# A change to a kernel

A Trainium2 kernel in raw Bass. Each change is traced through the code before it is run; then its result is given, and at the end why.

## The inputs

From the reference program:

~~~python
kernel_name = 'mk_sandwich_d1_jaxref_r8_4d51bd'
~~~

The reference program's inputs, by name, type and shape:

~~~text
L0_attn_x: float32 [4, 512, 128]
L0_attn_Wq: float32 [128, 128]
L0_attn_Wk: float32 [128, 128]
L0_attn_Wv: float32 [128, 128]
L0_attn_Wo: float32 [128, 128]
L0_ffn_w_ln1: float32 [128]
L0_ffn_Wq: float32 [128, 1024]
L0_ffn_Wkva: float32 [128, 48]
L0_ffn_Wkvb: float32 [16, 512]
L0_ffn_Wo: float32 [1024, 128]
L0_ffn_w_ln2: float32 [128]
L0_ffn_Wgate: float32 [128, 8]
L0_ffn_expert_bias: float32 [8]
L0_ffn_Wg: float32 [8, 128, 64]
L0_ffn_Wu: float32 [8, 128, 64]
L0_ffn_Wd: float32 [8, 64, 128]
L0_ffn_sWg: float32 [1, 128, 64]
L0_ffn_sWu: float32 [1, 128, 64]
L0_ffn_sWd: float32 [1, 64, 128]
~~~

## The kernel

This version passes the check below. Parts that the changes do not touch are left out, as marked.

~~~python
from contextlib import ExitStack
import concourse.bass as bass
from concourse import mybir
F32 = mybir.dt.float32
F32R = mybir.dt.float32r
BF16 = mybir.dt.bfloat16
ALU = mybir.AluOpType
ACT = mybir.ActivationFunctionType
AX = mybir.AxisListType
P = 128
B, T, C = 4, 512, 128
NT = T // P
H = 16
G, HG = 4, 4
D1 = C // H
NOPE, ROPE, LAT = 32, 32, 16
D2 = NOPE + ROPE
DK2 = LAT + ROPE
E, I = 8, 64
EPS = 1e-5
MROW = 96
TWO_ONES = 1.0 + 0x3F80 / 2.0 ** 23
NEG = -1e30
FILLS = 11
VALUES_AT = ((1, 0), (1, 1), (1, 2), (2, 0))
UNITS = 10
PHASES = ((1, 0), (1, 1), (1, 2), (2, 0), (1, 3), (2, 1), (2, 2), (2, 3))
NG = G * len(PHASES)
LAYER = [PHASES[n // G][0] for n in range(NG)]
SEQ = [PHASES[n // G][1] for n in range(NG)]
# ... lines 31 to 33 left out
def beside():
# ... lines 35 to 37 left out
    def row(b, *stages):
        out = []
        for (n, h), name, part in stages:
            out.append((n, h, name, b, part))
            if name in ("o1y", "lnb", "route"):
                out.append((*divmod(HG * n + h + 1, HG), name + "2", b, part))
        return out
    def experts(b, n, tight):
# ... lines 46 to 51 left out
        return row(b, *((divmod(k + s, HG), name, part) for s, (name, part) in zip(slots, order)))
# ... lines 53 to 62 left out
    plan += [(part // HG, part % HG, "clear2", 0, part) for part in range(G + 1)]
# ... lines 64 to 131 left out
for _, _, _stage, _b, _part in BESIDE:
    if _stage in ("shared", "pairA"):
        GATED_BEFORE[_stage, _b, _part] = _u
        _u = BANK0[_stage, _b, _part] + 1
QTILE = {}
for _, _, _stage, _b, _part in BESIDE:
    if _stage in ("qabs", "ropeB"):
        QTILE[_stage, _b, _part] = len(QTILE)
SCALE_OF, TURN_ORDER, _k = {}, {}, 0
for _, _, _stage, _b, _ in BESIDE:
    if _stage in ("ln1", "o1y2", "lna2", "o2y", "y3"):
        _k += 1
        SCALE_OF[{"ln1": "ln1n", "o1y2": "lna", "lna2": "lnb", "o2y": "rms2", "y3": "fin"}[_stage], _b] = _k
        _k += _stage == "lna2"
    if _stage in ("ln1n", "lnb", "rms2"):
        TURN_ORDER[_stage, _b] = len(TURN_ORDER)
ONT_AFTER, _k = {}, 0
for _, _, _stage, _b, _ in BESIDE:
    if _stage in ("o1T", "o2T"):
        _k += TAKES[_stage][0]
        ONT_AFTER[_stage, _b] = _k
def block_program(nc, x, wqkv, wo1, wkva, wq_nope, wq_rope, wkvb, wo2, ln1w, ln2w, wgate, gbias, wgu, wgu_s, wd,
                  wd_s, ident, masks, rope1, ropek, ropeq, rank, expert_rows, out):
    with ExitStack() as ctx:
        def sb(name, shape, dt=F32):
            return ctx.enter_context(nc.sbuf_tensor(name, shape, dt))
        def sem(name):
            return ctx.enter_context(nc.semaphore(name))
        wqkv_sb = sb("wqkv_sb", [P, 5, C])
        wo1_sb = sb("wo1_sb", [P, C])
        wkva_sb = sb("wkva_sb", [P, 2, P])
        wqr_sb = sb("wqr_sb", [P, 2, 4, P])
        wabs_sb = sb("wabs_sb", [P, 2, P])
        wco_sb = sb("wco_sb", [P, 2, C])
        ln1w_sb = sb("ln1w_sb", [P, 1])
        ln2w_sb = sb("ln2w_sb", [P, 1])
        wgate_sb = sb("wgate_sb", [P, E])
        gbias_sb = sb("gbias_sb", [P, E])
# ... lines 170 to 175 stand in the diff
        rank_sb = sb("rank_sb", [P, NT, E])
        erow = sb("erow", [P, 4, P], F32R)
        half = sb("half", [P, NT])
        xs = [sb(f"x{b}", [P, NT, C]) for b in range(B)]
        xn = sb("xn", [P, NT, C])
        y_b = sb("y_b", [P, NT, C])
        stats = sb("stats", [P, NT, 6])
        mv = [sb(f"mv{k}", [P, NT, 2]) for k in range(4)]
        ve = [sb(f"ve{k}", [P, NT]) for k in range(4)]
        rstd = [sb(f"rstd{k}", [P, NT]) for k in range(4)]
        nmean = [sb(f"nmean{k}", [P, NT]) if k != 2 else None for k in range(4)]
        sq = sb("sq", [P, NT])
        rstd_xn, nmean_xn = sb("rstd_xn", [P, NT]), sb("nmean_xn", [P, NT])
        sums = sb("sums", [P, NT])
        xT2 = sb("xT2", [P, T])
        terms = sb("terms", [P, 2, 2, T])
        whole = sb("whole", [P, 2, T])
        vc = sb("vc", [P, NT, C])
        QS1 = sb("QS1", [P, H, T], BF16)
        KS1 = sb("KS1", [P, H, T], BF16)
        V1 = sb("V1", [P, NT, H, 32])
        QC = sb("QC", [P, 2, 2, T], F32R)
        QS2 = sb("QS2", [P, H, T], F32R)
        K1 = sb("K1", [P, 2, T], F32R)
        K2 = sb("K2", [P, 2, T], F32R)
        V2 = sb("V2", [P, 2, NT, 32])
        NM = sb("NM", [P, NT, H])
# ... lines 203 to 209 stand in the diff
        rec = sb("rec", [P, NT, HG])
        ON1 = sb("ON1", [P, NT, H * D1])
        ONT = sb("ONT", [P, 2, T])
        CT = sb("CT", [P, T], F32R)[:]
        pa_flat = PA[:].rearrange("p a t -> p (a t)")[:, 8 * T:16 * T]
        pc_flat = PC[:].rearrange("p a b t -> p (a b t)")
        wqn_sb = pa_flat[0:NOPE, 0:H * C].rearrange("d (h c) -> d h c", h=H)
        wo2_sb = pa_flat[0:NOPE, H * C:2 * H * C].rearrange("d (h c) -> d h c", h=H)
        masks_sb = pc_flat[:, 0:2 * P].rearrange("p (a b) -> p a b", a=2)
        erow_sb = pc_flat[:, 2 * T:3 * T].rearrange("p (a b) -> p a b", a=4)
        wkvb_sb = pc_flat[0:NOPE, 3 * T:3 * T + H * LAT].rearrange("d (h r) -> d h r", h=H)
        wco_t = pc_flat[:, 3 * T + H * LAT:3 * T + 2 * H * LAT].rearrange("p (a b) -> p a b", a=2)
        q_flat = QS1[:].rearrange("p a t -> p (a t)").bitcast(F32)
        HH = q_flat[:, 0:5 * T].rearrange("p (n t) -> p n t", t=T)
        sg = q_flat[:, 5 * T:7 * T].rearrange("p (n t) -> p n t", t=T)
        xT3 = q_flat[:, 7 * T:8 * T]
        k_flat = KS1[:].rearrange("p a t -> p (a t)").bitcast(F32)
        y_c = k_flat[:, 0:T].rearrange("p (t c) -> p t c", t=NT)
        gs = k_flat[:, 2 * T:3 * T]
        wgu_sb = k_flat[:, 4 * T:6 * T].rearrange("p (k a i) -> p k a i", k=4, a=2)
        wd_sb = k_flat[:, 6 * T:7 * T].rearrange("p (k c) -> p k c", k=4)
        wgus_sb = k_flat[:, 7 * T:7 * T + 2 * I].rearrange("p (a i) -> p a i", a=2)
        wds_sb = k_flat[0:I, 7 * T + 2 * I:7 * T + 2 * I + C]
        gates = k_flat[:, 7 * T + 2 * I + C:7 * T + 2 * I + C + 7 * NT * E].rearrange("p (k t e) -> p k t e", k=7, t=NT)
        lg, probs, eq, key, s1, s2, comb = (gates[:, k] for k in range(7))
        mx = k_flat[:, 8 * T - NT:8 * T]
        room1 = sb("room1", [P, 4 * T])
        qp = room1[:, 0:3 * T // 2].bitcast(BF16).rearrange("p (a t) -> p a t", a=3)
        kp = room1[:, 3 * T // 2:3 * T].bitcast(BF16).rearrange("p (a t) -> p a t", a=3)
        xT1 = room1[:, 3 * T:4 * T]
        ON2 = room1[:, 0:2 * T].rearrange("p (t c) -> p t c", t=NT)
        hres = [sb("hres0", [P, NT, C])[:], room1[:, 3 * T:4 * T].rearrange("p (t c) -> p t c", t=NT),
                room1[:, 2 * T:3 * T].rearrange("p (t c) -> p t c", t=NT),
                k_flat[:, T:2 * T].rearrange("p (t c) -> p t c", t=NT)]
        scr_q = nc.dram_tensor("scr_q", [B, 3, P, T], BF16, kind="Internal")
        scr_k = nc.dram_tensor("scr_k", [B, 5, P, T], BF16, kind="Internal")
        scr_2 = nc.dram_tensor("scr_2", [B, 6, 2, P, T], F32, kind="Internal")
        ps = ctx.enter_context(nc.psum_tensor("ps", [P, 8, T], F32))
# ... lines 248 to 253 left out
        score_fill, fill_read = sem("score_fill"), sem("fill_read")
        rec_ready = sem("rec_ready")
        m_step, m_copied = sem("m_step"), sem("m_copied")
        m_stacked = [sem(f"m_stacked{g}") for g in range(G)]
# ... lines 258 to 275 left out
        gate_in, gate_exp, comb_ready, ct_high, ct_low = (sem("gate_in"), sem("gate_exp"), sem("comb_ready"),
                                                          sem("ct_high"), sem("ct_low"))
        tanh_ready, gated, h_ready = sem("tanh_ready"), sem("gated"), sem("h_ready")
        out_ready, out_sent = sem("out_ready"), sem("out_sent")
        FIRST_LOADS = ((ident_sb[:], ident[:]), (masks_sb, masks[:]))
        QKV_LOADS = ((wqkv_sb[:], wqkv[:]), (rope1_sb[:], rope1[:]))
        LOADS = ((wqn_sb, wq_nope[:]), (wo2_sb, wo2[:]), (wkvb_sb, wkvb[:]), (erow_sb, expert_rows[:]),
                 (wo1_sb[:], wo1[:]), (ln1w_sb[:], ln1w[:]), (wkva_sb[:], wkva[:]), (wqr_sb[:], wq_rope[:]),
                 (ropek_sb[:], ropek[:]), (ropeq_sb[:], ropeq[:]), (ln2w_sb[:], ln2w[:]),
                 (wgate_sb[:], wgate[:]), (gbias_sb[:], gbias[:]), (rank_sb[:], rank[:]))
        LATE_LOADS = ((wgu_sb, wgu[:]), (wgus_sb, wgu_s[:]), (wd_sb, wd[:]), (wds_sb, wd_s[:]))
        STORED1 = 16 * 8
        ALL_FIRST, ALL_QKV, ALL_LOADED = 16 * len(FIRST_LOADS), 16 * len(QKV_LOADS), 16 * len(LOADS)
        STACK_ZEROS, CONSTS, EROW, WCO = 1, 2, 3, 4
        HALF, QUERY_ZEROS, V1_ONES, LAYER2 = 1, 2, 3, 3 + G + 5
        def was_read(u):
            return bank_read[BANK[u]], USE[u] + 1
        def stream(engine_main, stages):
            for n in range(-3, LAST + 1):
                for hh in range(HG):
                    if n >= -2:
                        engine_main(n, hh)
                    for m, h, stage, b, part in BESIDE:
                        if (m, h) == (n, hh) and stage in stages:
                            stages[stage](b, part)
        block = ctx.enter_context(nc.Block())
        @block.sync
        def _(sp):
            x_seq = x.rearrange("(b n p) c -> b p n c", b=B, p=P)
            out_seq = out.rearrange("(b n p) c -> b p n c", b=B, p=P)
            sp.dma_start(xs[0][:], x_seq[0]).then_inc(x0_loaded, 16)
            for dst, src in FIRST_LOADS:
                sp.dma_start(dst, src).then_inc(loaded_first, 16)
            for dst, src in QKV_LOADS:
                sp.dma_start(dst, src).then_inc(loaded_qkv, 16)
            for dst, src in LOADS:
                sp.dma_start(dst, src).then_inc(loaded, 16)
            def turnmax(m, _):
                g = m % G
# ... lines 315 to 324 stand in the diff
                        sp.dma_start(xs[k][:], x_seq[k]).then_inc(x_loaded, 16)
            def store1(b, _):
                for a, ready in enumerate((high1, middle1, low1)):
                    sp.wait_ge(ready, 2 * (b + 1))
                    sp.dma_start(scr_q[b, a], qp[:, a, :]).then_inc(stored1, 16)
                    sp.dma_start(scr_k[b, a], kp[:, a, :]).then_inc(stored1, 16)
                    if a < 2:
                        sp.dma_start(scr_k[b, 3 + a], kp[:, a, :]).then_inc(stored1, 16)
            def load1(b, g):
                sp.wait_ge(stored1, STORED1 * (b + 1))
                if b == 0:
                    sp.wait_ge(consts_ready, CONSTS)
                    sp.wait_ge(cleared, QUERY_ZEROS)
                else:
                    sp.wait_ge(st_ready, UNITS * (first_group(1, b - 1) + g + 1))
                heads = slice(HG * g, HG * g + HG)
                q_parts = scr_q[b].rearrange("a (d h) t -> (a d) h t", h=H)[:, heads, :]
                k_parts = scr_k[b, 0:3].rearrange("a (d h) t -> (a d) h t", h=H)[:, heads, :]
                sp.dma_start(QS1[0:72, heads, :], bass.AP(q_parts.tensor, q_parts.offset, [[0, 3], *q_parts.ap]))\
                  .then_inc(stack1_in[g], 16)
                sp.dma_start(KS1[0:72, heads, :], bass.AP(k_parts.tensor, k_parts.offset, [[P * T, 3], *k_parts.ap]))\
                  .then_inc(stack1_in[g], 16)
            def store2(stage):
                def _(b, part):
                    c = QTILE[stage, b, part]
                    sp.wait_ge(q_low, c + 1)
                    tile = part if stage == "qabs" else 2 + part
                    sp.dma_start(scr_2[b, tile].rearrange("a p t -> p a t"), QC[:, c % 2, :, :].bitcast(F32))\
                      .then_inc(q_stored[c % 2], 16)
                return _
            def load2(b, g):
                tiles = [QTILE["qabs", b, 0], QTILE["qabs", b, 1], QTILE["ropeB", b, g]]
                for k in range(2):
                    sp.wait_ge(q_stored[k], 16 * max([c // 2 + 1 for c in tiles if c % 2 == k] + [1]))
                if b == 0:
                    sp.wait_ge(cleared, LAYER2)
                else:
                    sp.wait_ge(st_ready, UNITS * (first_group(2, b - 1) + g + 1))
                heads = slice(HG * g, HG * g + HG)
                for a in range(2):
                    for t in range(2):
                        sp.dma_start(QS2[DK2 * a + 8 * t:DK2 * a + 8 * t + 8, heads, :].bitcast(F32),
                                     scr_2[b, t, a].rearrange("(r h) t -> r h t", h=H)[:, heads, :])\
                          .then_inc(stack2_in[g], 16)
                    sp.dma_start(QS2[DK2 * a + LAT:DK2 * a + DK2, heads, :].bitcast(F32),
                                 scr_2[b, 2 + g, a].rearrange("(h d) t -> d h t", h=HG)).then_inc(stack2_in[g], 16)
            def experts_in(b, _):
                sp.wait_ge(st_ready, UNITS * (first_group(1, B - 1) + G))
                for dst, src in LATE_LOADS:
                    sp.dma_start(dst, src).then_inc(loaded_late, 16)
            def fin(b, _):
                sp.wait_ge(out_ready, b + 1)
                sp.dma_start(out_seq[b], xs[b][:]).then_inc(out_sent, 16)
            stream(lambda n, hh: None, dict(turnmax=turnmax, ln1=ln1, store1=store1, load1=load1, qabs=store2("qabs"), ropeB=store2("ropeB"),
                              load2=load2, experts_in=experts_in, fin=fin))
# ... lines 380 to 392 stand in the diff
                h = HG * (n % G) + hh
                f = n * FILLS + fills_of(hh)[0] + i
# ... lines 395 to 404 stand in the diff
                if LAYER[n] == 1:
                    pe.matmul(dst, KS1[:, h, q0:q0 + P], QS1[:, h, q0:T], start=True, stop=False)
                else:
                    for keys in (K1, K2):
                        pe.matmul(dst, keys[:, SEQ[n] % 2, q0:q0 + P], QS2[:, h, q0:T], start=(keys is K1), stop=False)
                return pe.matmul(dst[:, 0:P], identb[:], maskb[:, 1, :], start=False, stop=True)
            def scores_for_exp(n, hh, i):
                h = HG * (n % G) + hh
                u = n * UNITS + 5 * (hh // 2) + 2 * (hh % 2) + i
                if hh == 0 and i == 0:
                    pe.wait_ge(m_stacked[n % G], 16 * (n // G + 1))
                if u >= 3:
                    pe.wait_ge(exp_done, u - 2)
                bank = ps[:, ST0 + u % 3, :]
                tiles = (((0, T, h, 0),), ((0, 3 * P, h, 1), (3 * P, T, h, 3)), ((0, 256, h - 1, 2), (256, T, h, 2)))[i]
                for lo, hi, head, j in tiles:
                    mm = scores_t(bank[:, lo:hi], n, head, j)
                mm.then_inc(st_ready, 1)
            def values(n, j):
                if j == 0:
                    pe.wait_ge(exp_done, UNITS * (n + 1))
                    if n:
                        pe.wait_ge(on_ready, n)
                    if n % G == 0:
                        pe.wait_ge(v1_ready if LAYER[n] == 1 else v2_ready, SEQ[n] + 1)
                for hh in range(HG):
                    h = HG * (n % G) + hh
                    slot = h % 8
                    p = (PA[:, slot, 0:T], PA[:, slot, T:T + 3 * P], PC[:, slot // 2, hh % 2, :],
                         PA[:, slot, T + 3 * P:2 * T])[j]
                    v = V1[:, j, h, :] if LAYER[n] == 1 else V2[:, SEQ[n] % 2, j, :]
                    mm = pe.matmul(ps[32 * hh:32 * hh + 32, BK_O, P * j:T], v, p, start=(j == 0), stop=(j == NT - 1),
                                   skip_group_check=True)
                if j == NT - 1:
                    mm.then_inc(pv, 1)
            def turn_out(n):
                pe.wait_ge(ot_ready, n + 1)
                for t in range(NT):
                    mm = pe.transpose(ps[:, BK_O, P * t:P * t + P], OT[:, P * t:P * t + P], ident_sb[:])
                mm.then_inc(o_turned, 1)
            def main(n, hh):
                if hh == 0 and n + 2 < NG:
# ... lines 447 to 449 left out
                    if LAYER[m] == 1:
                        pe.wait_ge(stack1_in[m % G], 32 * (SEQ[m] + 1))
                    else:
                        pe.wait_ge(stack2_in[m % G], 96 * (SEQ[m] + 1))
                        pe.wait_ge(k_low, SEQ[m] + 1)
# ... lines 455 to 463 left out
            def bank(u):
# ... lines 465 to 467 left out
            def turnmax(n, _):
                pe.wait_ge(m_step, MSTEPS[n + 1])
                dst = bank(BANK0["turnmax", n, 0])
                for t in range(NT):
                    if LAYER[n] == 1:
                        mm = pe.transpose(dst[0:3 * HG, :].bitcast(BF16)[:, P * t:P * t + P],
                                          MB[:, t, :, :].rearrange("p a h -> p (a h)"), identb[:])
                    else:
                        mm = pe.transpose(dst[0:2 * HG, P * t:P * t + P],
                                          MF[:, t, :, :].bitcast(F32).rearrange("p a h -> p (a h)"), ident_sb[:])
                mm.then_inc(bank_full, 1)
            def turn_tile(stage):
                def _(b, part):
# ... lines 481 to 484 left out
                    dst = bank(u)
                    for t in range(NT):
                        mm = pe.transpose(dst[:, P * t:P * t + P], xn[:, t, :], ident_sb[:])
                    mm.then_inc(bank_full, 1)
                return _
            def project(u, w, xT, rows=P):
                pe.matmul(bank(u)[0:rows, :], w, xT, start=True, stop=True).then_inc(bank_full, 1)
# ... lines 492 to 500 left out
            def v1(b, _):
                dst = bank(BANK0["v1", b, 0])
                for t in range(NT):
                    mm = pe.matmul(dst[:, P * t:P * t + P], xT1[:, P * t:P * t + P], wqkv_sb[:, 4, :], start=True, stop=True)
                mm.then_inc(bank_full, 1)
            def wprod(b, _):
                u = BANK0["wprod", 0, 0]
                pe.wait_ge(loaded, ALL_LOADED)
                for k, w in enumerate((wqn_sb, wo2_sb)):
                    dst = bank(u + k)
                    for h in range(H):
                        mm = pe.matmul(dst[:, LAT * h:LAT * h + LAT], w[:, h, :], wkvb_sb[:, h, :], start=True, stop=True)
                    mm.then_inc(bank_full, 1)
            def wturn(b, _):
                u = BANK0["wturn", 0, 0]
                pe.wait_ge(*was_read(u - 1))
                dst = bank(u)
                for a in range(2):
                    mm = pe.transpose(dst[:, P * a:P * a + P], wco_t[:, a, :], ident_sb[:])
                mm.then_inc(bank_full, 1)
            def o1T(b, _):
                pe.wait_ge(on_ready, first_group(1, b) + G)
                dst = bank(BANK0["o1T", b, 0])
                for t in range(NT):
                    mm = pe.transpose(dst[:, P * t:P * t + P], ON1[:, t, :], ident_sb[:])
                mm.then_inc(bank_full, 1)
            def outputs(stage, ready, weights):
                def _(b, part):
                    pe.wait_ge(ont_ready, ready(b))
                    dst = bank(BANK0[stage, b, 0])
                    for t in range(NT):
                        for a, w in enumerate(weights):
                            mm = pe.matmul(dst[:, P * t:P * t + P], ONT[:, a, P * t:P * t + P], w, start=(a == 0),
                                           stop=(a == len(weights) - 1))
                    mm.then_inc(bank_full, 1)
# ... lines 536 to 540 left out
            def latv(b, _):
                pe.wait_ge(xT2_ready, b + 1)
                dst = bank(BANK0["latv", b, 0])
                for t in range(NT):
                    mm = pe.matmul(dst[:, LAT * t:LAT * t + LAT], xT2[:, P * t:P * t + P], wkva_sb[:, 0, 0:LAT], start=True,
                                   stop=True)
                mm.then_inc(bank_full, 1)
# ... lines 548 to 554 left out
            def o2T(b, _):
                pe.wait_ge(on_ready, first_group(2, b) + G)
                for a in range(2):
                    dst = bank(BANK0["o2T", b, 0] + a)
                    for t in range(NT):
                        mm = pe.transpose(dst[:, P * t:P * t + P], ON2[:, t, P * a:P * a + P], ident_sb[:])
                    mm.then_inc(bank_full, 1)
            def logit(b, _):
                pe.wait_ge(xT3_ready, b + 1)
                dst = bank(BANK0["logit", b, 0])
                for t in range(NT):
                    mm = pe.matmul(dst[:, E * t:E * t + E], xT3[:, P * t:P * t + P], wgate_sb[:], start=True, stop=True)
                mm.then_inc(bank_full, 1)
# ... lines 568 to 574 left out
            def combT(b, _):
                pe.wait_ge(comb_ready, b + 1)
                dst = bank(BANK0["combT", b, 0])
                for t in range(NT):
                    mm = pe.transpose(dst[0:E, P * t:P * t + P], comb[:, t, :], ident_sb[:])
                mm.then_inc(bank_full, 1)
# ... lines 581 to 583 left out
            def y3(b, _):
# ... lines 585 to 587 left out
                dst = bank(BANK0["y3", b, 0])
                for t in range(NT):
                    pe.matmul(dst[:, P * t:P * t + P], HH[0:I, 4, P * t:P * t + P], wds_sb, start=True, stop=False)
                    for k in range(4):
                        mm = pe.matmul(dst[:, P * t:P * t + P], HH[:, k, P * t:P * t + P], wd_sb[:, k, :], start=False,
                                       stop=(k == 3))
                mm.then_inc(bank_full, 1)
            def y3part(b, part):
                pe.wait_ge(h_ready, 5 * b + part + 1)
                dst = ps[:, BANK[BANK0["y3", b, 0]], :]
                for t in range(NT):
                    h, w = (HH[0:I, 4, P * t:P * t + P], wds_sb) if part == 0 else (HH[:, part - 1, P * t:P * t + P],
                                                                                   wd_sb[:, part - 1, :])
                    mm = pe.matmul(dst[:, P * t:P * t + P], h, w, start=(part == 0 and t == 0), stop=(part == 4),
                                   skip_group_check=True)
                if part == 4:
                    mm.then_inc(bank_full, 1)
            stream(main, dict(
                y3part=y3part, turnmax=turnmax, x1T=turn_tile("x1T"), q1=q1, k1=k1, v1=v1, wprod=wprod, wturn=wturn, o1T=o1T,
                o1y=outputs("o1y", lambda b: ONT_AFTER["o1T", b], [wo1_sb[:]]), x2T=turn_tile("x2T"), kst=kst, latv=latv,
                qabs=qabs, ropeA=ropeA, o2T=o2T,
                o2y=outputs("o2y", lambda b: ONT_AFTER["o2T", b], [wco_sb[:, 0, :], wco_sb[:, 1, :]]),
                x3T=turn_tile("x3T"), logit=logit, shared=shared, pairA=pairA, combT=combT, pairB=pairB, y3=y3))
        @block.scalar
        def _(act):
            def main(n, hh):
                if 0 <= n < NG:
                    h = HG * (n % G) + hh
                    u = n * UNITS + 5 * (hh // 2) + 2 * (hh % 2)
                    scale = (D1 if LAYER[n] == 1 else D2) ** -0.5
                    if hh == 0 and n >= 2:
                        act.wait_ge(pv, n - 1)
                    if n <= 1 and hh == 0:
                        act.wait_ge(consts_ready, WCO if n else CONSTS)
                    for k in range(2):
                        act.wait_ge(st_ready, u + k + 1)
                        act.activation(PA[:, h % 8, T * k:T * k + T], ps[:, ST0 + (u + k) % 3, :], ACT.Exp, scale=scale)\
                           .then_inc(exp_done, 1)
                    if hh % 2:
                        act.wait_ge(st_ready, u + 3)
                        act.activation(PC[:, (h % 8) // 2, :, :].rearrange("p a t -> p (a t)"), ps[:, ST0 + (u + 2) % 3, :],
                                       ACT.Exp, scale=scale).then_inc(exp_done, 1)
                if hh == 2 and 1 <= n <= NG:
                    act.wait_ge(pv, n)
                    if n >= 2:
                        act.wait_ge(o_turned, n - 1)
                    act.activation(OT[:], ps[:, BK_O, :], ACT.Copy).then_inc(ot_ready, 1)
            def full(u):
                act.wait_ge(bank_full, u + 1)
                return ps[:, bank_of(u), :]
            def turnmax(m, _):
                if m >= 2:
# ... lines 640 to 649 stand in the diff
                def _(b, part):
                    src = full(BANK0[stage, b, part])
                    act.activation(dst, src, ACT.Copy, scale=scale).then_inc(ready, 1)
                    act.wait_ge(ready, b + 1)
                    act.sem_inc(bank_read[bank_of(BANK0[stage, b, part])], 1)
                return _
            def parts1(b, _):
                for k, (stage, parts) in enumerate((("q1", qp), ("k1", kp))):
                    j = JOB0[stage, b, 0]
                    act.wait_ge(whole_ready, j + 1)
                    if b and k == 0:
                        act.wait_ge(stored1, STORED1 * b)
                    act.activation(parts[:, 0, :], whole[:, j % 2, :], ACT.Copy).then_inc(high1, 1)
            def parts1b(b, _):
                for k, (stage, parts) in enumerate((("q1", qp), ("k1", kp))):
                    j = JOB0[stage, b, 0]
                    act.wait_ge(rest1, 2 * b + k + 1)
                    act.activation(parts[:, 1, :], terms[:, j % 2, 0, :], ACT.Copy).then_inc(middle1, 1)
            def v1(b, _):
                src = full(BANK0["v1", b, 0])
                if b:
                    act.wait_ge(v1_ready, b)
                act.activation(vc[:].rearrange("p t c -> p (t c)"), src, ACT.Copy).then_inc(vc_ready, 1)
                act.wait_ge(vc_ready, b + 1)
                act.sem_inc(bank_read[bank_of(BANK0["v1", b, 0])], 1)
            def turned(stage):
                def _(b, part):
                    for a in range(TAKES[stage][0]):
                        u = BANK0[stage, b, 0] + a
                        src = full(u)
                        act.activation(ONT[:, a, :], src, ACT.Copy).then_inc(ont_ready, 1)
                        act.wait_ge(ont_ready, ONT_AFTER[stage, b] - TAKES[stage][0] + a + 1)
                        act.sem_inc(bank_read[bank_of(u)], 1)
                return _
            def kst2(b, _):
                j = JOB0["kst", b, 0]
                act.wait_ge(whole_ready, j + 1)
                if b >= 2:
# ... lines 688 to 690 left out
                act.activation(K1[0:2 * DK2, b % 2, :], whole[0:2 * DK2, j % 2, :], ACT.Copy).then_inc(k_high, 1)
            def latv(b, _):
                src = full(BANK0["latv", b, 0])
# ... lines 694 to 697 left out
                act.activation(V2[:, b % 2, :, 0:LAT], src[:, 0:NT * LAT].rearrange("p (t r) -> p t r", t=NT), ACT.Copy)\
# ... lines 699 to 704 left out
            def qabs(b, part):
                c = QTILE["qabs", b, part]
                src = full(BANK0["qabs", b, part])
                slot_sent(c)
                act.activation(QC[:, c % 2, 0, :], src, ACT.Copy).then_inc(q_high, 1)
            def ropeB(b, part):
# ... lines 711 to 713 left out
                act.activation(QC[:, c % 2, 0, :], whole[:, j % 2, :], ACT.Copy).then_inc(q_high, 1)
# ... lines 715 to 717 left out
            def o1y(b, _):
                u = BANK0["o1y", b, 0]
                src = full(u)
                if b:
                    act.wait_ge(x1_ready, b)
                act.activation(y_b[:].rearrange("p t c -> p (t c)"), src, ACT.Copy).then_inc(y_ready, 1)
                act.wait_ge(y_ready, b + 1)
                act.sem_inc(bank_read[bank_of(u)], 1)
            def affine(dst, src, scales, adds):
                for t in range(NT):
                    last = act.activation(dst[:, t, :], src[:, t, :], ACT.Identity, scale=scales[:, t:t + 1],
                                          bias=adds[:, t:t + 1] if adds else 0.0)
                return last
# ... lines 731 to 756 left out
            def combT(b, _):
                src = full(BANK0["combT", b, 0])
                act.activation(CT[0:E, :], src[0:E, :], ACT.Copy).then_inc(ct_high, 1)
            def tanh(stage):
                def _(b, part):
                    k = 5 * b + (0 if stage == "shared" else part + 1)
                    rows = I if stage == "shared" else P
                    src = full(BANK0[stage, b, part])
                    if k >= 2:
                        act.wait_ge(gated, k - 1)
                    act.activation(sg[0:rows, k % 2, :], src[0:rows, :], ACT.Tanh, scale=0.5).then_inc(tanh_ready, 1)
# ... lines 768 to 775 left out
        def _(pool):
# ... lines 777 to 783 left out
            def scale(stage, chain):
# ... lines 785 to 793 left out
            def lna(b, _):
                pool.wait_ge(y_normed, b + 1)
                pool.tensor_tensor(xs[b][:], xs[b][:], y_b[:], ALU.add).then_inc(x1_ready, 1)
            def lna2(b, _):
                scale("lna2", 1)(b, 0)
# ... lines 799 to 802 left out
                step(pool.tensor_scalar(sq[:], sq[:], EPS, None, ALU.add))
# ... lines 804 to 808 left out
            def fin(b, _):
                pool.wait_ge(yc_normed, b + 1)
                pool.tensor_tensor(xs[b][:], xs[b][:], y_c, ALU.add).then_inc(out_ready, 1)
# ... lines 812 to 814 left out
            def clear2(_, part):
                if part < G:
                    clear(pool.memset(QS2[64:P, HG * part:HG * part + HG].bitcast(F32), 0.0), V1_ONES + 1 + part)
                else:
                    n = V1_ONES + G
                    clear(pool.memset(V2[:], 1.0), n + 1)
                    clear(pool.memset(K1[:].bitcast(F32), 0.0), n + 2)
                    clear(pool.memset(K2[:].bitcast(F32), 0.0), n + 3)
                    clear(pool.memset(CT.bitcast(F32), 0.0), n + 4)
                    clear(pool.memset(K1[MROW:P].bitcast(F32), 1.0), n + 5)
            def add_terms(stage):
                def _(b, part):
                    j = JOB0[stage, b, part]
                    pool.wait_ge(terms_ready, j + 1)
                    pool.tensor_tensor(whole[:, j % 2, :], terms[:, j % 2, 0, :], terms[:, j % 2, 1, :], ALU.add)\
# ... lines 830 to 850 left out
                pool.wait_ge(q_high, c + 1)
                if c:
                    pool.wait_ge(q_low, c)
                pool.tensor_tensor(QC[:, c % 2, 1, :], whole[:, j, :], QC[:, c % 2, 0, :].bitcast(F32), ALU.subtract)\
                    .then_inc(q_low, 1)
                pool.wait_ge(q_low, c + 1)
                pool.sem_inc(job_done[j], 1)
            clear(pool.memset(half[:], -0.5), HALF)
            clear(pool.memset(QS1[64:P].bitcast(F32), 0.0), QUERY_ZEROS)
            clear(pool.memset(V1[:], 1.0), V1_ONES)
            stream(lambda n, hh: None, dict(
                clear2=clear2, ln1=scale("ln1", 0), q1=add_terms("q1"), k1=add_terms("k1"), parts1=parts1, parts1b=parts1b, v1c=v1c,
                o1y2=scale("o1y2", 1), lna=lna, lna2=lna2, kst=add_terms("kst"), ropeA=add_terms("ropeA"), ropeB=ropeB,
                o2y=scale("o2y", 2), y3=scale("y3", 3), fin=fin))
        @block.vector
        def _(dve):
            steps = [0]
            def step(ins):
                steps[0] += 1
                ins.then_inc(dve_step, 1)
                dve.wait_ge(dve_step, steps[0])
            def moments(src, chain):
                for t in range(NT):
                    last = dve.bn_stats(stats[:, t, :], src[:, t, :])
                step(last)
                for t in range(NT):
                    last = dve.bn_aggr(mv[chain][:, t, :], stats[:, t, :])
                step(last)
            def layer_var(chain):
                dve.tensor_scalar(nmean[chain][:], mv[chain][:, :, 0], -1.0, None, ALU.mult)
                dve.tensor_scalar(ve[chain][:], mv[chain][:, :, 1], EPS, None, ALU.add).then_inc(var_ready, 1)
            def full(u):
                dve.wait_ge(bank_full, u + 1)
                return ps[:, bank_of(u), :]
            def reduce_fill(n, k, src, dst):
                dve.wait_ge(score_fill, n * FILLS + k + 1)
                dve.tensor_reduce(dst, src, AX.X, ALU.max, negate=True).then_inc(fill_read, 1)
            def maximum(n, hh, i):
# ... lines 889 to 897 stand in the diff
                if i == 0:
                    dve.wait_ge(fill_read, (n + 1) * FILLS)
                    if n:
                        dve.wait_ge(bank_full, BANK0["turnmax", n - 1, 0] + 1)
                elif MSTEPS[n] + i < MSTEPS[n + 1]:
                    dve.wait_ge(m_step, MSTEPS[n] + i)
                if LAYER[n] == 1:
                    if i == 0:
                        dve.tensor_copy(MB[:, :, 0, :], m).then_inc(m_step, 1)
                    elif i == 1:
                        dve.tensor_tensor(MRest[:], m, MB[:, :, 0, :], ALU.subtract).then_inc(m_step, 1)
                    elif i == 2:
                        dve.tensor_copy(MB[:, :, 1, :], MRest[:]).then_inc(m_step, 1)
                    else:
                        dve.tensor_tensor(MB[:, :, 2, :], MRest[:], MB[:, :, 1, :], ALU.subtract).then_inc(m_step, 1)
                elif i == 0:
                    dve.tensor_copy(MF[:, :, 0, :], m).then_inc(m_step, 1)
                elif i == 1:
                    dve.tensor_tensor(MF[:, :, 1, :], m, MF[:, :, 0, :].bitcast(F32), ALU.subtract).then_inc(m_step, 1)
            def divide(n, i):
                w, on = (D1, ON1) if LAYER[n] == 1 else (LAT, ON2)
                bank = ps[:, BK_O, :].rearrange("p (t h d) -> p t h d", t=NT, h=HG)
                if i == 0:
                    dve.wait_ge(o_turned, n + 1)
                    dve.reciprocal(rec[:], bank[:, :, :, w]).then_inc(rec_ready, 1)
                    return
                dve.wait_ge(rec_ready, n + 1)
                if n % G == 0 and SEQ[n]:
                    stage = "o1T" if LAYER[n] == 1 else "o2T"
                    dve.wait_ge(bank_full, BANK0[stage, SEQ[n] - 1, 0] + TAKES[stage][0])
                if n == first_group(2, 0):
                    dve.wait_ge(stored1, STORED1 * B)
                dve.tensor_tensor(on[:].rearrange("p t (h d) -> p t h d", h=H)[:, :, HG * (n % G):HG * (n % G) + HG, :],
                                  bank[:, :, :, 0:w], rec[:].unsqueeze(3).to_broadcast([P, NT, HG, w]), ALU.mult)\
                   .then_inc(on_ready, 1)
            def main(n, hh):
                split, out = hh == 0 and 0 <= n + 1 < NG, hh == 0 and 2 <= n <= NG + 1
                for i in range(4):
                    if split:
                        split_max(n + 1, i)
                    if out and i < 2:
                        divide(n - 2, i)
                    if n + 2 < NG and i < 2 + hh % 2 + hh // 3:
                        maximum(n + 2, hh, i)
            def ln1(b, _):
                if b == 0:
                    dve.wait_ge(x0_loaded, 16)
                else:
                    dve.wait_ge(x_loaded, 16 * (B - 1))
                moments(xs[b], 0)
                layer_var(0)
            def consts(b, _):
# ... lines 950 to 955 stand in the diff
                def _(b, part):
                    u, j = BANK0[stage, b, part], JOB0[stage, b, part]
                    if j >= 2:
                        dve.wait_ge(job_done[j % 2], j // 2)
                    for k in range(2):
                        src = full(u + k)
                        if u == BANK0["q1", 0, 0] and k == 0:
                            dve.wait_ge(loaded_qkv, ALL_QKV)
                        last = dve.tensor_tensor(terms[:, j % 2, k, :], src, table[:, k, :], ALU.mult)
                        last.then_inc(bank_read[bank_of(u + k)], 1)
                    dve.wait_ge(*was_read(u + 1))
                    dve.sem_inc(terms_ready, 1)
                return _
            def wprod(b, _):
                dve.wait_ge(loaded, ALL_LOADED)
                dve.tensor_copy(erow[:], erow_sb).then_inc(consts_ready, 1)
                u = BANK0["wprod", 0, 0]
                dve.tensor_copy(wabs_sb[:].rearrange("p a b -> p (a b)").rearrange("p (r h) -> p r h", h=H),
                                full(u)[:, 0:H * LAT].rearrange("p (h r) -> p r h", h=H)).then_inc(bank_read[bank_of(u)], 1)
                dve.tensor_copy(wco_t.rearrange("p a b -> p (a b)"), full(u + 1)[:, 0:H * LAT])\
                   .then_inc(bank_read[bank_of(u + 1)], 1)
            def wturn(b, _):
                u = BANK0["wturn", 0, 0]
                dve.tensor_copy(wco_sb[:].rearrange("p a b -> p (a b)"), full(u)[:, 0:2 * P]).then_inc(bank_read[bank_of(u)], 1)
                dve.wait_ge(*was_read(u))
                dve.sem_inc(consts_ready, 1)
            def o1y2(b, _):
                dve.wait_ge(y_ready, b + 1)
                if b:
                    dve.wait_ge(hres_ready, b)
                moments(y_b, 1)
                layer_var(1)
            def lna2(b, _):
                dve.wait_ge(x1_ready, b + 1)
                moments(xs[b], 1)
                layer_var(1)
            def kst2(b, _):
                j = JOB0["kst", b, 0]
                dve.wait_ge(k_high, b + 1)
                dve.tensor_tensor(K2[0:2 * DK2, b % 2, :], whole[0:2 * DK2, j % 2, :],
                                  K1[0:2 * DK2, b % 2, :].bitcast(F32), ALU.subtract).then_inc(k_low, 1)
# ... lines 997 to 1007 left out
            def o2y(b, _):
                u = BANK0["o2y", b, 0]
                dve.wait_ge(hres_ready, b + 1)
                dve.tensor_tensor(hres[b], hres[b], full(u).rearrange("p (t c) -> p t c", t=NT), ALU.add)\
# ... lines 1012 to 1015 left out
                dve.scalar_tensor_tensor(out=ve[2][:], in0=sums[:], scalar=EPS, in1=mv[2][:, :, 1], op0=ALU.add,
                                         op1=ALU.add).then_inc(var_ready, 1)
            def wide(v):
                return v.unsqueeze(2).to_broadcast([P, NT, E])
            def logit(b, _):
                u = BANK0["logit", b, 0]
                dve.tensor_tensor(lg, full(u)[:, 0:NT * E].rearrange("p (t e) -> p t e", t=NT),
                                  gbias_sb[:].unsqueeze(1).to_broadcast([P, NT, E]), ALU.add).then_inc(bank_read[bank_of(u)], 1)
# ... lines 1024 to 1032 left out
            def route(b, _):
                dve.wait_ge(gate_exp, b + 1)
                choose(probs, s1)
                step(dve.scalar_tensor_tensor(out=lg, in0=s1, scalar=-2.0, in1=probs, op0=ALU.mult, op1=ALU.add))
            def route2(b, _):
                choose(lg, s2)
                step(dve.tensor_tensor(s1, s1, s2, ALU.add))
                step(dve.tensor_tensor(s2, probs, s1, ALU.mult))
                step(dve.tensor_reduce(mx, s2, AX.X, ALU.add))
# ... lines 1042 to 1050 left out
            def gate(stage):
                def _(b, part):
# ... lines 1053 to 1058 left out
                    dve.scalar_tensor_tensor(out=gs[0:rows, :], in0=sg[0:rows, k % 2, :], scalar=1.0,
                                             in1=full(u)[0:rows, :], op0=ALU.add, op1=ALU.mult).then_inc(gated, 1)
                    dve.wait_ge(gated, k + 1)
                    dve.sem_inc(bank_read[bank_of(u)], 1)
                    last = dve.scalar_tensor_tensor(out=HH[0:rows, row, :], in0=gs[0:rows, :], scalar=0.5,
                                                    in1=full(u + 1)[0:rows, :], op0=ALU.mult, op1=ALU.mult)
                    last.then_inc(bank_read[bank_of(u + 1)], 1)
# ... lines 1066 to 1076 left out
            def y3(b, _):
# ... lines 1078 to 1080 left out
                dve.tensor_tensor(y_c, hres[b], full(u).rearrange("p (t c) -> p t c", t=NT), ALU.add)\
# ... lines 1082 to 1085 left out
            dve.memset(KS1[64:P].bitcast(F32), 0.0).then_inc(consts_ready, 1)
# ... lines 1087 to 1091 left out
def _constants(np):
    ident = np.eye(P, dtype=np.float32)
    k_above_q = np.triu(np.full((P, P), NEG, np.float32), 1)
# ... lines 1095 to 1107 left out
    ropeq = np.tile(rope2, (HG, 1, 1))
# ... lines 1109 to 1152 left out
~~~

## The check

Each version is built for the chip and then run in the instruction-level simulator with its race detector on. The run must end, and the outputs must be finite and agree with the reference within bounds. A version can fail by a data race, a semaphore race, a deadlock, NaN or inf, wrong values, a read of memory that it has not written, or a refusal by the build. The simulator fills memory that was never written with NaN and refuses most reads of bytes that still belong to an earlier tile.

## Change 1, to the kernel above

~~~diff
--- before.py
+++ after.py
@@ -170,6 +170,7 @@
         ident_sb = sb("ident_sb", [P, P])
         identb = sb("identb", [P, P], BF16)
         maskb = sb("maskb", [P, 2, P], BF16)
+        below = sb("below", [P, T], BF16)
         rope1_sb = sb("rope1_sb", [P, 2, T])
         ropek_sb = sb("ropek_sb", [P, 2, T])
         ropeq_sb = sb("ropeq_sb", [P, 2, T])
@@ -203,7 +204,8 @@
         MB = sb("MB", [P, NT, 3, HG], BF16)
         MRest = sb("MRest", [P, NT, HG])
         MF = sb("MF", [P, NT, 2, HG], F32R)
-        MP = sb("MP", [3 * HG, 2, T])
+        MP_sb = sb("MP", [32 + 3 * HG, T])
+        MP = [MP_sb[32 * k:32 * k + 3 * HG, :] for k in range(2)]
         PA = sb("PA", [P, 8, 2 * T])
         PC = sb("PC", [P, 4, 2, 256])
         OT = sb("OT", [P, T])
@@ -315,10 +317,10 @@
                 sp.wait_ge(m_copied, m + 1)
                 if LAYER[m] == 1:
                     sp.dma_start(QS1[MROW:MROW + 3, HG * g:HG * g + HG, :],
-                                 MP[:, m % 2, 0:T // 2].bitcast(BF16)).then_inc(m_stacked[g], 16)
+                                 MP[m % 2][:, 0:T // 2].bitcast(BF16)).then_inc(m_stacked[g], 16)
                 else:
                     sp.dma_start(QS2[MROW:MROW + 2, HG * g:HG * g + HG, :].bitcast(F32),
-                                 MP[0:2 * HG, m % 2, :]).then_inc(m_stacked[g], 16)
+                                 MP[m % 2][0:2 * HG, :]).then_inc(m_stacked[g], 16)
             def ln1(b, _):
                 if b == 0:
                     for k in range(1, B):
@@ -380,13 +382,12 @@
             sp.wait_ge(out_sent, 16 * B)
         @block.tensor
         def _(pe):
-            def products(dst, n, h, i, k):
+            def products(dst, n, h, i, k, first, masked):
                 if LAYER[n] == 1:
-                    pe.matmul(dst, QS1[0:MROW, h, P * i:P * i + P], KS1[0:MROW, h, 0:P * k], start=True, stop=False)
+                    q, keys = QS1[0:MROW, h, P * i:P * i + P], KS1[0:MROW, h, 0:P * k]
                 else:
-                    pe.matmul(dst, QS2[0:MROW, h, P * i:P * i + P], K1[0:MROW, SEQ[n] % 2, 0:P * k], start=True,
-                              stop=False)
-                return pe.matmul(dst[:, P * (k - 1):P * k], identb[:], maskb[:, 0, :], start=False, stop=True)
+                    q, keys = QS2[0:MROW, h, P * i:P * i + P], K1[0:MROW, SEQ[n] % 2, 0:P * k]
+                return pe.matmul(dst, q, keys, start=first, stop=not masked, skip_group_check=masked)
             def fills_of(hh):
                 return 2 * hh + hh // 2, 2 + hh % 2 + hh // 3
             def scores_for_max(n, hh, i):
@@ -395,10 +396,13 @@
                 if f >= 2:
                     pe.wait_ge(fill_read, f - 1)
                 bank = ps[:, f % 2, :]
-                heads = (1, 1, 2, 4)[i]
+                heads, w = (1, 1, 2, 4)[i], P * (4 - i)
                 for j in range(heads):
-                    w = P * (4 - i)
-                    mm = products(bank[:, w * j:w * j + w], n, h - heads + 1 + j, 3 - i, 4 - i)
+                    mm = products(bank[:, w * j:w * j + w], n, h - heads + 1 + j, 3 - i, 4 - i, j == 0, heads > 1)
+                if heads > 1:
+                    last = bank.rearrange("p (a k) -> p a k", a=heads)[:, :, w - P:w]
+                    mm = pe.matmul(last, identb[:], maskb[:, 0, :].unsqueeze(1).to_broadcast([P, heads, P]), start=False,
+                                   stop=True, skip_group_check=True)
                 mm.then_inc(score_fill, 1)
             def scores_t(dst, n, h, j):
                 q0 = P * j
@@ -640,10 +644,10 @@
                     act.wait_ge(m_stacked[(m - 2) % G], 16 * ((m - 2) // G + 1))
                 src = full(BANK0["turnmax", m, 0])
                 if LAYER[m] == 1:
-                    act.activation(MP[:, m % 2, 0:T // 2].bitcast(BF16), src[0:3 * HG, :].bitcast(BF16)[:, 0:T],
+                    act.activation(MP[m % 2][:, 0:T // 2].bitcast(BF16), src[0:3 * HG, :].bitcast(BF16)[:, 0:T],
                                    ACT.Copy).then_inc(m_copied, 1)
                 else:
-                    act.activation(MP[0:2 * HG, m % 2, :], src[0:2 * HG, :], ACT.Copy).then_inc(m_copied, 1)
+                    act.activation(MP[m % 2][0:2 * HG, :], src[0:2 * HG, :], ACT.Copy).then_inc(m_copied, 1)
                 act.wait_ge(m_copied, m + 1)
                 act.sem_inc(bank_read[bank_of(BANK0["turnmax", m, 0])], 1)
             def take(stage, dst, ready, scale=1.0):
@@ -889,9 +893,15 @@
                 h = HG * (n % G) + hh
                 k = 2 * hh + hh // 2 + i
                 bank = ps[:, (n * FILLS + k) % 2, :]
-                src, dst = ((bank, NM[:, 3, h:h + 1]), (bank[:, 0:3 * P], NM[:, 2, h:h + 1]),
-                            (bank.rearrange("p (a k) -> p a k", a=2), NM[:, 1, h - 1:h + 1]),
-                            (bank.rearrange("p (a k) -> p a k", a=4), NM[:, 0, h - hh:h + 1]))[i]
+                if i < 2:
+                    w = P * (4 - i)
+                    dve.wait_ge(score_fill, n * FILLS + k + 1)
+                    dve.tensor_tensor_reduce(out=bank[:, 0:w], in0=bank[:, 0:w], in1=below[:, T - w:T], scale=-1.0,
+                                             scalar=-NEG, op0=ALU.add, op1=ALU.min, accum_out=NM[:, 3 - i, h:h + 1])\
+                       .then_inc(fill_read, 1)
+                    return
+                src, dst = ((bank.rearrange("p (a k) -> p a k", a=2), NM[:, 1, h - 1:h + 1]),
+                            (bank.rearrange("p (a k) -> p a k", a=4), NM[:, 0, h - hh:h + 1]))[i - 2]
                 reduce_fill(n, k, src, dst)
             def split_max(n, i):
                 m = NM[:, :, HG * (n % G):HG * (n % G) + HG]
@@ -950,6 +960,8 @@
                 dve.wait_ge(loaded_first, ALL_FIRST)
                 dve.tensor_copy(identb[:], ident_sb[:])
                 dve.tensor_copy(maskb[:], masks_sb)
+                dve.memset(below[:, 0:3 * P], 0.0)
+                dve.tensor_copy(below[:, 3 * P:T], masks_sb[:, 0, :])
                 dve.wait_ge(consts_ready, STACK_ZEROS)
                 dve.memset(KS1[MROW:P].bitcast(F32), TWO_ONES).then_inc(consts_ready, 1)
             def rotation(stage, table):
~~~

### Trace

1. Hunks in order.
 - Adds `below`, [P, T] BF16 in SBUF.
 - Replaces `MP` [12, 2, T] with `MP_sb` [44, T] and two partition slices, 0:12 and 32:44.
 - Re-points the two `turnmax` DMAs on sync to `MP[m % 2]`.
 - Gives `products` the flags `first` and `masked`, and drops its per-head mask matmul.
 - `scores_for_max`: one mask matmul for all heads of a fill when `heads > 1`, none when `heads == 1`. Banks 0 and 1 (`f % 2`), semaphores `score_fill` and `fill_read`.
 - Re-points the ACT writers of MP.
 - `maximum`: for i < 2, a `tensor_tensor_reduce` over the bank and `below`, into NM; for i ≥ 2 the old `reduce_fill`, indexed by `i - 2`.
 - `consts`: fills `below` with a memset and a copy.

2. Space. `below` takes 512 × 2 = 1024 bytes per partition. MP goes from 2 × 512 × 4 = 4096 to 2048 bytes. The total falls by 1 KiB, so no space refusal arises here.

3. MP slices. For m = 0 the slice is partitions 0..11, for m = 1 it is 32..43; 32 + 3·4 = 44 is the tensor's height. In layer 1, ACT reads `src[0:3 * HG, :].bitcast(BF16)[:, 0:T]`, shape [12, 512], and writes `MP[m % 2][:, 0:T // 2].bitcast(BF16)`, 256 fp32 columns = 512 bf16. In layer 2 both sides are [8, 512]. The output starts on quadrant 0 or 1 and the input on quadrant 0. Is a shift of partitions on ACT a problem? The operands have separate start addresses, and 32 is a quadrant boundary with 12 rows inside it. No printed rule or code line forbids it.

4. MP ordering. ACT for m ≥ 2 waits `m_stacked[(m - 2) % G]` at 16·((m−2)//G + 1), so the DMA that read slot m % 2 has landed before the overwrite. Sync waits `m_copied` ≥ m + 1. For m = 2, slot 0 was last read by m = 0's DMA and the wait is `m_stacked[0]` ≥ 16. For m = 31 it is slot 1, last used by m = 29, with `m_stacked[1]` ≥ 128. Both slots stay disjoint bytes. The DMA counts [3, 4, 512] against [12, 512] and [2, 4, 512] against [8, 512] agree, and the partition dim is dim 0. Closed.

5. Matmul flags, heads == 1 (i = 0, 1). `products(..., j == 0, heads > 1)` gives start=True, stop=True, no skipped check: a complete one-instruction group over 512 or 384 columns. `mm` is that matmul, so `score_fill` increments once, on the producing instruction. Does any omitted mask leave scores above the diagonal? That is step 8.

6. Matmul flags, heads == 2 (i = 2, w = 256). Head h−1 writes columns 0:256 with start=True; head h writes 256:512 with start=False. By the Trainium skill's PSUM page, the first matmul clears the written bits of the whole 2 KiB bank over the quadrants written. All 128 partitions are written, so the second finds clear bits and overwrites. The columns are disjoint, which is the page's first permitted idiom. With heads == 4 (i = 3, w = 128), heads 1 to 3 behave alike at 128, 256 and 384. Could a stale sum from fill f−2 be added? No: j = 0 always clears first, and matmuls run in program order.

7. The joint mask. `last` is `bank` viewed [128, heads, 512/heads], and 512/heads equals w in both cases. For heads = 2 it takes columns 128:256 and 384:512; the query tile is 3−i = 1 and the diagonal key tile is k−1 = 1, the second half of each head. For heads = 4, w − P = 0, so it takes all 512 columns. The moving operand broadcasts maskb to [128, heads, 128], N = 256 or 512, within one bank and the 512 limit. All bits are set by then, so it adds. Identity times mask gives the mask per head. Both operands are bf16, as the old mask matmul's were. The skipped check is on every matmul of that group, so a later start=True fill meets no half-tracked group; `y3part` mixes the same way in a bank that others use. Closed.

8. The fused reduce. The call reads scores + `below`, scales by −1, and takes the minimum from the initial 1e30: min(−(s + m)) = −max(s + m), which is what `negate=True` gave. i = 0: w = 512, `below[:, 0:512]`, the mask on the last 128, where query tile 3 meets key tile 3. i = 1: w = 384, `below[:, 128:512]`, 256 zeros then the mask, query tile 2 against key tile 2. Targets are `NM[:, 3, h]` and `NM[:, 2, h]`, as before. Each row has its diagonal unmasked, so the minimum is finite and below 1e30. The formula for this operation's `scale` and `scalar` is not in the Trainium skill; the arguments fit only the reading above.

9. Legality. One tensor input is PSUM and one SBUF, within the VectorE limit of one PSUM tensor input. `out` is fp32 in PSUM, a 4-byte write, exactly over `in0`, elementwise with equal addresses. The accumulator goes to fp32 NM. A bf16 in1 beside an fp32 in0 is converted on read. Both inputs start in quadrant 0.

10. Does the new PSUM write collide? PE for fill f waits `fill_read` ≥ f − 1, so f − 2 in the same bank is finished; f − 1 uses the other bank. `fill_read` sits on the writing instruction. VectorE writes leave the written bits alone, and the next fill begins with start=True. Trip f = 2 waits for 1; the last, f = 351, waits for 350. Fills per group: 2 + 3 + 2 + 4 = 11 = FILLS. The DVE index `k = 2 * hh + hh // 2 + i` is 0, 1 | 2, 3, 4 | 5, 6 | 7..10, matching `fills_of`. Closed.

11. NM to its reader. `split_max` waits `fill_read` ≥ (n + 1)·FILLS before reading NM, and the increments are on the reducing instructions, so the accumulator's write has its wait, provided the update covers the accumulator read. The old tensor list for i ≥ 2 has two entries and `i - 2` is 0 or 1.

12. Writers of `below`. Memset 0:384 and copy 384:512 are disjoint and cover all 512 columns. Is there an order to the first reduce on DVE, since queue order alone is not visibility? The later KS1 memset raises `consts_ready` to 2; `load1` at b = 0 waits `consts_ready` ≥ CONSTS before the stack DMAs; PE waits `stack1_in`; `score_fill` follows; DVE waits on it. If those two writes finish with or before the memset that signals, as `identb` and `maskb` also rely on, the chain closes.

13. Source of the copy. `masks_sb` lies in PC's first 256 columns, loaded under `loaded_first`, for which DVE waits. ACT first overwrites PC after waiting `consts_ready` ≥ CONSTS at n = 0; the new read precedes that increment in DVE's queue. −1e30 in bf16 stays finite. The content of `masks` index 0 is in left-out lines; `maskb[:, 0, :]` copies the same slice for the same purpose.

14. Waits. The edited blocks drop no wait: the i < 2 branch repeats `score_fill`, n·FILLS + k + 1. No cycle is added.

15. Weighing. No printed line yields a fault. The riskiest access is the in-place PSUM write by the fused reduce, closed by `pe.wait_ge(fill_read, f - 1)`. What remains open is the builder's acceptance of the fused form with minimum and mixed dtypes. The forecast is that the version passes.

Verdict before the run: it passes the check (chance of passing: 76 in 100).

### Result

The version passed the check. It also gave the right result on a Trainium2 chip.

## Why change 1 passed

A near version failed with a data race:

~~~text
RaceCondition: Single-core race (core 0)
WRITE(unread) without proper synchronization with prior op WRITE(unread) which is DVE instruction #39, but this WRITE is only synchronized with DVE instructions through #38.
Prior Instruction I-6579 : DVE TENSOR_TENSOR_REDUCE_ADD_MIN wait:S[score_fill]>=1 out=[dt.bfloat16@unread_set:[[512, 128], [1, 512]], dt.float32@NM_set+48:[[64, 128], [1, 1]]] in=[dt.float32@ps_set:[[4096, 128], [1, 512]], dt.bfloat16@below_set:[[512, 128], [1, 512]], 1000000000000000000000000000000, -1] isa_opcode=174 verify=True op_name=TENSOR_TENSOR_REDUCE_ADD_MIN rd1_en=True subdim=0 shape=CustomDveShape.TTSS imm2=0.0 row=1 perf_max=0 stateful=False 
[cut]
~~~

From that version to this one:

~~~diff
--- before.py
+++ after.py
@@ -171,5 +171,5 @@
         identb = sb("identb", [P, P], BF16)
         maskb = sb("maskb", [P, 2, P], BF16)
-        below, unread = sb("below", [P, T], BF16), sb("unread", [P, T], BF16)
+        below = sb("below", [P, T], BF16)
         rope1_sb = sb("rope1_sb", [P, 2, T])
         ropek_sb = sb("ropek_sb", [P, 2, T])
@@ -897,5 +897,5 @@
                     w = P * (4 - i)
                     dve.wait_ge(score_fill, n * FILLS + k + 1)
-                    dve.tensor_tensor_reduce(out=unread[:, 0:w], in0=bank[:, 0:w], in1=below[:, T - w:T], scale=-1.0,
+                    dve.tensor_tensor_reduce(out=bank[:, 0:w], in0=bank[:, 0:w], in1=below[:, T - w:T], scale=-1.0,
                                              scalar=-NEG, op0=ALU.add, op1=ALU.min, accum_out=NM[:, 3 - i, h:h + 1])\
                        .then_inc(fill_read, 1)
~~~

The riskiest place is the throwaway full-width output of `tensor_tensor_reduce`. Only `accum_out` is wanted, but `out` still writes w columns on every call.

In this version `out=bank[:, 0:w]`, with `bank` chosen by `(n * FILLS + k) % 2`. Consecutive fills use different banks. The next DVE write to the same bank, at fill f + 2 at the earliest, first waits `score_fill` ≥ f + 3. PE raises that only after its own `pe.wait_ge(fill_read, f - 1)`, which for fill f + 2 asks for f + 1, so reduce f has completed. The wait that protects PE's refill thus also orders the two DVE writes.

The near version sent `out` to one shared `unread`. The message names instruction #39, which waits `score_fill>=1` and writes `NM_set+48`: the first fill (3 · 16 + 0 = 48). A later write to `unread` is synchronized only through #38. Its partner is cut; likely it is fill 1, whose PE side has no `fill_read` wait because f < 2. The wait on `score_fill` ≥ 2 then proves nothing about reduce 0.

The deciding rule: two DVE writes to the same bytes need a completed wait or an explicit drain between them, even on one queue. The VectorE page warns likewise only for same-engine read-after-write.

The trace in hindsight. Step 10 decided it: its `fill_read` ≥ f − 1 with alternating banks is the chain that also orders the DVE writes, though it tested PE against DVE and never DVE against DVE. The recounts hold: 11 fills, 352 in all, last f = 351 waiting for 350, and `m_stacked[1]` ≥ 128 for m = 31. Step 8 guessed the reduce formula, step 12 rested on an "If", step 11 on a "provided", and step 13 on left-out mask contents. The result settles that the fused form builds with bf16 `below` and minimum, and that the values agree; the chip run gave the right result too.

To carry over. When a reduction is replaced by a fused DVE instruction that also writes a full-width output nobody reads, check that each reuse of that output's bytes follows a wait on the earlier instruction's completion, since in this case queue order alone was refused.
